# A change to a kernel

A Trainium2 kernel in raw Bass. Each change is traced through the code before it is run; then its result is given, and at the end why.

## The inputs

The reference program's inputs, by name, type and shape:

~~~text
x: float32 [12500, 256]
src: int32 [200000]
dst: int32 [200000]
edge_weight1: float32 [200000, 1]
L0_gnn_Wq: float32 [256, 256]
L0_gnn_Wk: float32 [256, 256]
L0_gnn_Wv: float32 [256, 256]
L0_gnn_Wp: float32 [256, 256]
L0_gnn_bp: float32 [256]
L0_gnn_ln1_g: float32 [256]
L0_gnn_ln1_b: float32 [256]
L0_gnn_ln2_g: float32 [256]
L0_gnn_ln2_b: float32 [256]
L0_gnn_W1: float32 [256, 1024]
L0_gnn_b1: float32 [1024]
L0_gnn_W2: float32 [1024, 256]
L0_gnn_b2: float32 [256]
L1_gnn_W_lin: float32 [256, 256]
L1_gnn_b_lin: float32 [256]
L1_gnn_W_gat: float32 [256, 256]
L1_gnn_attn_l: float32 [8, 32]
L1_gnn_attn_r: float32 [8, 32]
L1_gnn_gat_bias: float32 [256]
~~~

## The kernel

This version passes the check below. Parts that the changes do not touch are left out, as marked.

~~~python
from contextlib import ExitStack
import concourse.bass as bass
from concourse import mybir
F32 = mybir.dt.float32
I32 = mybir.dt.int32
ALU = mybir.AluOpType
ACT = mybir.ActivationFunctionType
AXX = mybir.AxisListType.X
P = 128
N, D, H, E = 12500, 256, 8, 200000
HD = D // H
FFN = 4 * D
# ... lines 13 to 16 left out
NSPAN = -(-E // SPAN)
ST = 8
CH = 2 * ST
RW = CH + 1
# ... lines 21 to 28 left out
BIG = 1.0e30
# ... lines 30 to 37 left out
class Chain:
    def __init__(self, eng, sem, per):
        self.eng, self.sem, self.per, self.k, self.n = eng, sem, per, 0, 0
    def start(self, n):
        self.k, self.n = 0, n
    def did(self, ins):
        ins.then_inc(self.sem, 1)
        self.k += 1
    def sync(self):
        self.eng.wait_ge(self.sem, self.n * self.per + self.k)
    def seq(self, ins):
        self.did(ins)
        self.sync()
    def end(self):
        assert self.k == self.per, (self.k, self.per)
class Blk:
    def __init__(self, n, layer):
        self.n, self.layer, self.c = n, layer, n + layer * NB
        self.par, self.tri, self.half = n % 2, n % 3, n // 2
        self.live = 0 <= n < NB
# ... lines 58 to 84 left out
def build(nc, x, last, edges, span_src, Wq, Wk, Wv, Wp, bp, g1, b1n, g2, b2n, W1, b1, W2, b2,
          Wl, bl, Wg, al, ar, gb, out):
    ctx = ExitStack()
    with ctx:
        def sb(name, shape, dt=F32):
            return ctx.enter_context(nc.sbuf_tensor(name, shape, dt))
# ... lines 91 to 102 left out
        ident = sb("ident", [P, P])
        ones = sb("ones", [P, P])
# ... lines 105 to 126 left out
        qs = sb("qs", [P, ST, D])
        erq = sb("erq", [P, ST, H])
        oh = sb("oh", [P, 3, CH, P])
        oht = sb("oht", [P, 2, 4, P])
        oh0 = sb("oh0", [P, 2, 2])
        prod = sb("prod", [P, 2, 2, D])
        absd = sb("absd", [P, 2, 4, P])
        ev = sb("ev", [P, 4, 2, HV])
        acc = sb("acc", [P, 2, ST, HV])
# ... lines 136 to 154 stand in the diff
        bank = [ctx.enter_context(nc.psum_tensor(f"bank{i}", [P, 512], F32)) for i in range(8)]
        used = [0]
        def carve(n):
            a = used[0]
            used[0] += n
            assert used[0] <= GW
            return Gf[:, a:a + n]
        st = sb("st", [P, 4, 6])
        mv = sb("mv", [P, 4, 2])
# ... lines 164 to 206 left out
        cmpe = [ev[:, :, :, :].rearrange("p a k n -> p (a k n)")[:, c * NT:(c + 1) * NT] for c in range(LC)]
        S_ = {}
        for name in """const_made gather_free stats_made setup_loaded path_dve path_pe w_loaded
            q_x0 q_x1 q_x2 q_x3 q_dve q_rstd q_relu q_tr q_hT q_mm q_ka q_st0 q_st1 q_st2 q_st3 q_vq
            rec_ld rec_f slots sel_made x_mm x_cp fields mask_made er_made tables span_rdy rows_rdy
            m_w m_wge m_acc m_h m_x m_dve0 m_dve1 m_dve2 m_var1 m_var2 m_var3 m_rs1 m_rs2 m_rs3
            m_tr0 m_tr1 m_tr2 m_cp0 m_cp1 m_cp2 m_mm0 m_mm1 m_mm2 m_w1 m_gelu f_tr f_cp f_mm f_w
            m_sxm m_sh2 m_sft m_rdacc m_fo m_xmb f_neg0 f_lin m_xb m_hb m_h1b f_in0 f_in1 f_in2 f_in3 f_in4 f_in5 f_max f_rec f_att f_bias f_pos f_neg f_out f_st0 f_st1 f_st2""".split():
            S_[name] = sem(name)
# ... lines 216 to 222 stand in the diff
        gat = [[sem(f"gat{p}_{s}") for s in range(ST)] for p in range(2)]
        def gathered(layer, m):
            return 32 * (m // (2 * ST) + 1 + layer * len(range(m % (2 * ST), NSPAN, 2 * ST)))
        def ohs_made(B, s):
# ... lines 227 to 233 stand in the diff
        def hc(ap):
            return ap.rearrange("p (h c) -> p h c", h=H)
        def hv(ap):
            return ap.rearrange("p (h w) -> p h w", h=H)
        @block.sync
        def _(sp):
            sp.dma_start(last_i[:, :], last.rearrange("(p c) -> p c", c=LC)).then_inc(S_["setup_loaded"], 16)
            sp.dma_start(last_row, last.rearrange("(o n) -> o n", o=1)).then_inc(S_["setup_loaded"], 16)
            for w, src in ((w_v, Wv), (w_kq[:, :, 0:D], Wk), (w_kq[:, :, D:2 * D], Wq)):
# ... lines 243 to 280 left out
            def spans_of(layer, b):
                base = layer * (NSPAN + 1)
                return nc.values_load_multi_w_load_instructions(
                    ready_rows[layer][:, b * ST:(b + 1) * ST], engines=[mybir.EngineType.SP], min_val=base + 1,
                    max_val=base + NSPAN + 1)[1]
# ... lines 286 to 288 left out
            def q_phase():
# ... lines 290 to 298 left out
                for par in range(2):
                    sp.wait_ge(acs[0][par], 32 * (NB // 2))
# ... lines 301 to 331 left out
            def dst_rows(B, s, n):
                p, r = step_at(B, s - ST)
                if p.live:
# ... lines 335 to 351 left out
            for par in range(2):
                sp.wait_ge(acs[1][par], 32 * (NB // 2))
# ... lines 354 to 358 left out
                sp.dma_start(fin_xm[k], xm_tab[bass.ds(t * P, P), :]).then_inc(S_[f"f_in{k}"], 16)
                sp.dma_start(fin_h[k], h2t_tab[bass.ds(t * P, P), :]).then_inc(S_[f"f_in{k}"], 16)
            for t in range(NT):
                f_load(t)
            for k in range(3):
                sp.wait_ge(S_[f"f_st{k}"], 16 * len(range(k, NT, 3)))
        @block.gpsimd
        def _(pool):
            cm = S_["const_made"]
# ... lines 368 to 374 stand in the diff
                      allow_small_or_imprecise_dtypes=True).then_inc(cm, 1)
            pool.iota(steps[:, :], [[1, NS]], base=0, channel_multiplier=0,
                      allow_small_or_imprecise_dtypes=True).then_inc(cm, 1)
            pool.iota(spanid[:, :], [[1, LC]], base=0, channel_multiplier=LC,
                      allow_small_or_imprecise_dtypes=True).then_inc(cm, 1)
            pool.iota(span_row[:, :], [[P, LC]], base=0, channel_multiplier=1,
                      allow_small_or_imprecise_dtypes=True).then_inc(cm, 1)
            def rstd(k, ready, n, done):
# ... lines 383 to 389 stand in the diff
                tab = (kv_tab, ft_tab)[layer]
                for m in range(NSPAN + LAND[layer]):
                    if m < NSPAN:
                        old = m - SLOTS[layer]
                        if old >= 0:
                            if old % ST == 0:
                                free = nc.values_load_multi_w_load_instructions(
                                    free_row[0:1, old:min(old + ST, NSPAN)], engines=[mybir.EngineType.Pool],
                                    min_val=layer * NS + 1, max_val=layer * NS + NS)[1]
                            pool.wait_ge(E_["ev_made"], free[old % ST])
# ... lines 400 to 420 left out
            def m_turn(t):
                if on(2, t):
                    pool.wait_ge(S_["m_dve1"], M1 * (t - 2) + M1)
                    wait(pool, S_["m_dve2"], M2 * (t - 3) + 1)
                    pool.tensor_tensor(h1b, h1, v_b2, ALU.add).then_inc(S_["m_h1b"], 1)
# ... lines 426 to 428 left out
                if on(2, t):
                    pool.wait_ge(S_["m_x"], 16 * (t - 1))
                    wait(pool, S_["m_dve2"], M2 * (t - 3) + 5)
                    pool.tensor_tensor(xb, xt, v_b2n, ALU.add).then_inc(S_["m_xb"], 1)
                if on(0, t):
                    pool.wait_ge(S_["m_h"], 16 * (t + 1))
                    wait(pool, S_["m_dve1"], M1 * (t - 1) + 1)
                    pool.tensor_tensor(hb, ht, v_bp, ALU.add).then_inc(S_["m_hb"], 1)
                if on(3, t):
                    pool.wait_ge(S_["m_dve2"], M2 * (t - 3) + 5)
                    wait(pool, S_["m_sxm"], 16 * (t - 3))
                    pool.tensor_tensor(xmb, xm, v_blr, ALU.add).then_inc(S_["m_xmb"], 1)
            m_turns(pool, m_turn)
            pool.wait_ge(S_["m_sxm"], 16 * NT)
            pool.wait_ge(S_["m_sh2"], 16 * NT)
            pool.wait_ge(S_["m_sft"], 16 * NT)
            pool.wait_ge(S_["tables"], 9)
            gathers(1)
            for t in range(NT):
                pool.wait_ge(S_["f_att"], t + 1)
                wait(pool, S_["f_neg"], t - 2)
                pool.tensor_tensor(fin_b[t % 3], fin_a[t % 3], v_gb, ALU.add).then_inc(S_["f_bias"], 1)
        @block.scalar
# ... lines 452 to 458 stand in the diff
                    act.wait_ge(S_["q_dve"], QN * (t + 1))
                    wait(act, S_[f"q_st{a}"], 48 * laps[0])
                    act.activation(hts[a], qns[a], ACT.Relu).then_inc(S_["q_relu"], 1)
                if not isinstance(t, int) or 1 <= t <= NT:
                    act.wait_ge(S_["q_tr"], t)
                    wait(act, S_["q_mm"], t - 4)
                    copy(hTs[b], bank[b % 2][:, 0:D], S_["q_hT"])
                if not isinstance(t, int) or t >= 2:
                    act.wait_ge(S_["q_mm"], t - 1)
                    wait(act, S_[f"q_st{c}"], 48 * laps[2])
                    copy(kvos[c][:, 0:D], bank[2 + c % 2][:, 0:D], S_["q_ka"])
                    act.activation(qos[c], bank[2 + c % 2][:, D:2 * D], ACT.Copy,
                                   scale=float(HD) ** -0.5).then_inc(S_["q_ka"], 1)
                if isinstance(t, int) and t < 6:
                    step_records(t)
            def step_records(e):
                o = (dsts, prevs, bms)[e // 2]
# ... lines 476 to 481 stand in the diff
            tiles(act, q_turn)
            def distances(B, g):
                for k in range(4):
                    act.activation(absd[:, g % 2, k, :], lane[:, :], ACT.Abs, scale=-1.0,
                                   bias=dloc[:, B.n, 4 * g + k:4 * g + k + 1]).then_inc(E_["ohd"], 1)
            def onehots(B, g):
                act.wait_ge(E_["ohd"], 16 * B.c + 4 * g + 4)
                act.activation(oh[:, B.tri, 4 * g:4 * g + 4, :].rearrange("p c n -> p (c n)"),
                               absd[:, g % 2, :, :].rearrange("p c n -> p (c n)"), ACT.Relu, scale=-1.0,
                               bias=ones[:, 0:1]).then_inc(E_["oh_made"], 1)
            def turned(B, g):
                act.wait_ge(E_["oht_tr"], B.c * 4 + g + 1)
                if g == 2:
                    act.wait_ge(E_["oh0_made"], 2 * B.c + 2)
                copy(oht[:, g % 2, :, :].rearrange("p c n -> p (c n)"), bank[0][:, :], E_["oht_cp"])
            def first_node(B):
                act.wait_ge(E_["oht_cp"], ohs_made(B, 0) if B.layer else B.c * 4 + 1)
                copy(oh0[:, B.par, 0:1], oht[:, 0, 0, 0:1], E_["oh0_made"])
                act.activation(oh0[:, B.par, 1:2], oht[:, 0, 0, 0:1], ACT.Identity, scale=-1.0,
                               bias=ones[:, 0:1]).then_inc(E_["oh0_made"], 1)
            def link_rows(B):
# ... lines 503 to 532 stand in the diff
                act.wait_ge(E_["dmade"], B.c + 1)
                act.activation(ex[:, B.par, :], df[:, :], ACT.Exp).then_inc(E_["ex_made"], 1)
            def sum_store(layer, B, h):
                act.wait_ge(E_["accd"], B.c * ST + 4 * h + 4)
                r = (2 * B.n + h) * 4 * P
                act.dma_start(sums[r:r + 4 * P, :].rearrange("(p j) w -> p j w", j=4),
                              acc[:, B.par, 4 * h:4 * h + 4, :]).then_inc(acs[layer][B.par], 16)
            def er_rows(B, s):
                v = act.value_load(tile_row[0:1, bass.ds(B.n * ST + s, 1)], min_val=0, max_val=NT - 1)
                act.wait_ge(E_["qexp"], (B.c - 1) * ST + s + 1)
                copy(erq[:, s, :], er_all[:, bass.ds(v * H, H)], S_["er_made"])
            def edge_phase(layer):
                def turn(B):
                    A = B.on(-1)
                    for s in range(ST):
                        if s == 1 and A.live:
                            row_values(A)
                        if s == 2 and A.live:
                            rescale(A)
                        if s == 4 and A.live:
                            factors(A)
                        if s == 4 and B.live:
                            link_rows(B)
                        if s == 6 and B.live:
                            links(B)
                            if B.on(1).live:
                                first_node(B.on(1))
                        if s % 2 == 0:
                            C, r = step_at(B, s + 4)
                            if C.live and layer == 0:
                                turned(C, r // 2)
                            C, r = step_at(B, s + 6)
                            if C.live:
                                distances(C, r // 2)
                        else:
                            C, r = step_at(B, s + 5)
                            if C.live:
                                onehots(C, r // 2)
                        C, r = step_at(B, s - 15)
                        if C.live and r % 4 == 3:
                            sum_store(layer, C, r // 4)
                        if layer == 1:
                            C, r = step_at(B, s + 4)
                            if C.live:
                                er_rows(C, r)
                        if s == 1 and A.live:
                            entering(A)
                            carried(A)
                        if s == 3 and A.live:
                            weights(A)
# ... lines 583 to 597 left out
            def m_turn(t):
                if on(2, t):
                    act.wait_ge(S_["m_tr1"], t - 1)
                    copy(h1T, bank[4][:, 0:D], S_["m_cp1"])
# ... lines 602 to 608 left out
                if on(0, t):
                    act.wait_ge(S_["m_tr0"], t + 1)
                    copy(atT, bank[4][:, 0:D], S_["m_cp0"])
                if on(3, t):
# ... lines 613 to 616 left out
                    act.activation(h2T, bank[5][:, 0:D], ACT.Relu).then_inc(S_["m_cp2"], 1)
                if isinstance(t, int) and t == 0:
                    folded()
            def folded():
                for c in range(2):
                    act.activation(blr[:, c * P:(c + 1) * P], ones[:, :], ACT.Copy,
                                   scale=v_bl[:, c:c + 1]).then_inc(S_["f_cp"], 1)
                act.wait_ge(S_["f_tr"], 1)
                copy(w_lt, bank[6][:, :], S_["f_cp"])
                act.wait_ge(S_["f_mm"], 1)
                for b, w in ((5, w_lge[:, 0, :]), (7, w_lge[:, 1, :]), (3, v_lge)):
                    copy(w, bank[b][:, 0:D + 2 * H], S_["f_w"])
            m_turns(act, m_turn)
            edge_phase(1)
            act.activation(neg, ident[:, :], ACT.Copy, scale=-1.0).then_inc(S_["f_neg0"], 1)
            for t in range(NT + 3):
                if t < NT:
# ... lines 634 to 636 left out
                    act.activation(fin_p[t % 3], fin_b[t % 3], ACT.Relu).then_inc(S_["f_pos"], 1)
                    act.activation(fin_n[t % 3], fin_b[t % 3], ACT.Relu, scale=-0.01).then_inc(S_["f_neg"], 1)
                if t >= 3:
                    u = t - 3
                    rows = min(P, N - u * P)
                    act.wait_ge(S_["f_out"], u + 1)
                    act.dma_start(out[u * P:u * P + rows, :], fin_o[u % 3][0:rows, :]).then_inc(S_[f"f_st{u % 3}"], 16)
        @block.tensor
        def _(pe):
            def mm(o, a, r, first=True, end=True):
# ... lines 647 to 653 stand in the diff
                for k in range(2):
                    mm(bank[4 + k][:, 0:half], ones[:, :], cmp_[c][:, k * half:(k + 1) * half],
                       c == 0, c == LC - 1)
                m = mm(bank[6][:, 0:NT], ones[:, :], cmpe[c], c == 0, c == LC - 1)
            m.then_inc(S_["path_pe"], 1)
            pe.wait_ge(S_["w_loaded"], 48)
            def q_turn(t, slots, laps):
                _, b, c = slots
                if not isinstance(t, int) or 1 <= t <= NT:
                    pe.wait_ge(S_["q_relu"], t)
                    wait(pe, S_["q_hT"], t - 2)
                    tr(bank[b % 2][:, 0:P], hts[b][:, 0:P])
                    tr(bank[b % 2][:, P:D], hts[b][:, P:D]).then_inc(S_["q_tr"], 1)
                if not isinstance(t, int) or t >= 2:
# ... lines 668 to 670 left out
                    for k in range(2):
                        mm(bank[2 + c % 2][:, :], hTs[c][:, k * P:(k + 1) * P], w_kq[:, k, :], k == 0, k == 1)
                    for k in range(2):
                        m = mm(bank[4 + c % 2][:, 0:D], hTs[c][:, k * P:(k + 1) * P], w_v[:, k, :], k == 0, k == 1)
# ... lines 675 to 677 left out
            def step_records(e):
# ... lines 679 to 682 left out
                for j in range(LC):
                    w = min(P, NS - j * P)
                    o = bank[6 + j // 4][:, j % 4 * P:j % 4 * P + w]
                    if j:
                        mm(o, rec[:, j - 1, e * P:(e + 1) * P], sel[:, j - 1, P:P + w], True, False)
                    m = mm(o, rec[:, j, e * P:(e + 1) * P], sel[:, j, 0:w], j == 0, True)
                m.then_inc(S_["x_mm"], 1)
            tiles(pe, q_turn)
            def turns(B, g):
                pe.wait_ge(E_["oh_made"], B.c * 4 + g + 1)
                wait(pe, E_["oht_cp"], B.c * 4 + g)
                for k in range(4):
                    m = tr(bank[0][:, k * P:(k + 1) * P], oh[:, B.tri, 4 * g + k, :])
                m.then_inc(E_["oht_tr"], 1)
            def spread(layer, B, s):
# ... lines 698 to 710 left out
                for k in range(2):
                    if layer == 0:
                        m = mm(bank[2 + s % 2][:, k * D:(k + 1) * D], oht[:, (s // 2) % 2, 2 * (s % 2) + k, :], qs[:, s, :])
                    else:
                        m = mm(bank[2 + s % 2][:, k * H:(k + 1) * H], ohs[s][:, k * P:(k + 1) * P], erq[:, s, :])
                m.then_inc(E_["qexp"], 1)
            def agg(B, s):
                pe.wait_ge(E_["ev_made"], B.c * ST + s + 1)
                o = sums_bank(B, s)
                mm(o, oh[:, B.tri, 2 * s, :], ev[:, s % 4, 0, :], True, False)
                mm(o, oh[:, B.tri, 2 * s + 1, :], ev[:, s % 4, 1, :], False, True).then_inc(E_["agg"], 1)
            def scores_turned(B):
                pe.wait_ge(E_["smade"], B.c + 1)
# ... lines 724 to 742 stand in the diff
            def edge_phase(layer):
                def turn(B):
                    A = B.on(-1)
                    for s in range(ST):
                        if s == 0 and A.live:
                            scores_turned(A)
                        if s % 2 == 0 and layer == 0:
                            C, r = step_at(B, s + 4)
                            if C.live:
                                turns(C, r // 2)
                        C, r = step_at(B, s + 2)
                        if C.live:
                            spread(layer, C, r)
                        C, r = step_at(B, s - 12)
                        if C.live:
                            agg(C, r)
                        if s == 0 and A.live:
                            row_values(A)
                        if s == 1 and A.live:
# ... lines 762 to 769 stand in the diff
                for g in range(2 if layer == 0 else 0):
                    turns(z, g)
                for s in range(2):
# ... lines 773 to 778 stand in the diff
                def turned(b, at_, src, done):
                    tr(bank[b][:, at_:at_ + P], src[:, 0:P])
                    tr(bank[b][:, at_ + P:at_ + D], src[:, P:D]).then_inc(done, 1)
                def product(o, a, w, done):
                    for c in range(2):
                        m = mm(o, a[:, c * P:(c + 1) * P], w[:, c, :], c == 0, c == 1)
                    m.then_inc(done, 1)
                if on(2, t):
                    pe.wait_ge(S_["m_dve1"], M1 * (t - 2) + M1)
# ... lines 788 to 794 left out
                if on(2, t):
                    u = t - 2
                    pe.wait_ge(S_["m_cp1"], u + 1)
                    for f in range(FC):
                        for c in range(2):
                            m = mm(bank[2 + f // 4][:, (f % 4) * P:(f % 4 + 1) * P],
# ... lines 801 to 806 left out
                if on(2, t):
                    wait(pe, S_["m_dve2"], M2 * (u - 1) + 1)
                    for f in range(FC):
                        pe.wait_ge(S_["m_gelu"], FC * u + f + 1)
                        m = mm(bank[1][:, 0:D], gT[:, f * P:(f + 1) * P], w_2[:, f, :], f == 0, f == FC - 1)
# ... lines 812 to 821 left out
            def folded(product):
                for j in range(2):
                    for i in range(2):
                        m = tr(bank[6][:, (2 * j + i) * P:(2 * j + i + 1) * P], w_l[:, i, j * P:(j + 1) * P])
# ... lines 826 to 828 left out
                for i, b in ((0, 5), (1, 7)):
                    for j in range(2):
                        mm(bank[b][:, 0:D + 2 * H], w_lt[:, (2 * j + i) * P:(2 * j + i + 1) * P], w_ge[:, j, :],
# ... lines 832 to 836 left out
            for t in range(NT):
                k = t % FR
                o = bank[t % 3][:, 0:D]
                pe.wait_ge(S_[f"f_in{k}"], 48 * (t // FR + 1))
                wait(pe, S_["f_out"], t - 2)
                for c in range(2):
                    mm(o, fin_h[k][:, c * P:(c + 1) * P], w_l[:, c, :], c == 0, False)
                mm(o, ident[:, :], fin_xm[k], False, False)
                pe.wait_ge(S_["f_neg"], t + 1)
                mm(o, neg, fin_n[t % 3], False, True).then_inc(S_["f_lin"], 1)
# ... lines 847 to 861 stand in the diff
            c0.seq(V.tensor_copy(last_f[:, :], last_t[:, :]))
            c0.seq(V.tensor_tensor(last_s[:, :], last_f[:, :], spanid[:, :], ALU.add))
            for c in range(LC):
                V.tensor_scalar(cmp_[c], steps[:, :], last_s[:, c:c + 1], None,
                                ALU.is_gt).then_inc(S_["path_pe"], 1)
                V.tensor_scalar(cmpe[c], steps[:, 0:NT], last_f[:, c:c + 1], None,
                                ALU.is_ge).then_inc(S_["path_pe"], 1)
            dve.wait_ge(S_["path_pe"], 2 * LC + 1)
            half = NS // 2
            for k in range(2):
                c0.seq(V.tensor_tensor(tile_of[:, k * half:(k + 1) * half], steps[:, k * half:(k + 1) * half],
                                       bank[4 + k][:, 0:half], ALU.subtract))
            c0.seq(V.memset(same[:, 0:1], 0.0))
            c0.seq(V.tensor_tensor(same[:, 1:NS], tile_of[:, 1:NS], tile_of[:, 0:NS - 1], ALU.is_equal))
            c0.seq(V.tensor_tensor(endf[:, :], bank[6][0:1, 0:NT], steps[0:1, 0:NT], ALU.add))
            c0.seq(V.tensor_copy(endstep[:, :], endf[:, :]))
            c0.seq(V.tensor_scalar(endq[:, :], endstep[:, :], 2, None, ALU.logical_shift_right))
            c0.seq(V.scalar_tensor_tensor(endstep[:, :], endq[:, :], 4.0 * P - 4.0, endstep[:, :], ALU.mult, ALU.add))
            for k in range(2):
                c0.seq(V.tensor_copy(span_of[:, k * half:(k + 1) * half], bank[4 + k][:, 0:half]))
# ... lines 882 to 886 left out
            cq = Chain(dve, S_["q_dve"], QN)
            def q_turn(t, slots, laps):
                if not isinstance(t, int) or t < NT:
# ... lines 890 to 893 left out
                    cq.seq(V.bn_stats(st[:, 0, :], xts[a]))
                    dve.sem_inc(S_["stats_made"], 1)
                    cq.seq(V.bn_aggr(mv[:, 0, :], st[:, 0, :]))
                    V.tensor_scalar(vr[:, 0:1], mv[:, 0, 1:2], EPS, None, ALU.add).then_inc(S_["q_rstd"], 1)
                    dve.wait_ge(S_["q_rstd"], 2 * t + 2)
                    cq.did(V.tensor_scalar(qns[a], xts[a], mv[:, 0, 0:1], vr[:, 1:2],
                                           ALU.subtract, ALU.mult))
                    cq.end()
# ... lines 902 to 909 left out
            def fields(k):
                if k == 0:
                    dve.wait_ge(S_["x_cp"], 12)
                    V.tensor_tensor(lks[:, :, :], dsts, prevs, ALU.not_equal).then_inc(S_["fields"], 1)
                    V.scalar_tensor_tensor(dlocs[:, :, :], tile_of[:, :].unsqueeze(2).to_broadcast([P, NS, 2]), -float(P),
                                           dsts, ALU.mult, ALU.add).then_inc(S_["fields"], 1)
                else:
                    dve.wait_ge(S_["fields"], k + 1)
                if k == 0:
                    for layer in range(2):
# ... lines 920 to 922 left out
                        V.tensor_scalar(ready_rows[layer], span_of[r:r + 1, :], 1.0 + layer * (NSPAN + 1), None,
                                        ALU.add).then_inc(S_["tables"], 1)
                    V.tensor_scalar(last_row, last_row, 7, None, ALU.logical_shift_right).then_inc(S_["tables"], 1)
                if k == 1:
# ... lines 927 to 929 left out
                    V.scalar_tensor_tensor(free_row, last_row[:, 0:NSPAN], 1.0, steps[0:1, 0:NSPAN],
                                           ALU.add, ALU.add).then_inc(S_["tables"], 1)
                    V.tensor_scalar(tile_of[:, :], tile_of[:, :], float(P), span_row[:, 0:1],
                                    ALU.mult, ALU.add).then_inc(S_["slots"], 1)
# ... lines 934 to 940 left out
                if k == 3:
                    dve.wait_ge(S_["slots"], 5)
                    V.scalar_tensor_tensor(slot_rows[0], span_of[32:33, :], 2.0 * WIDTH[0], slot_rows[0],
                                           ALU.mult, ALU.add).then_inc(S_["tables"], 1)
                if k == 1:
                    V.scalar_tensor_tensor(mtv, dlocs[:, :, :], -float(P - 1), dlocs[:, :, :],
                                           ALU.add, ALU.mult).then_inc(S_["fields"], 1)
                if k == 2:
                    V.tensor_scalar(mtv, mtv, 0.0, -BIG, ALU.is_gt, ALU.mult).then_inc(S_["fields"], 1)
                if k == 3:
                    V.tensor_tensor(bms[:, :, :], bms[:, :, :], mtv, ALU.add).then_inc(S_["fields"], 1)
            def masks():
                V.tensor_scalar(free_row, free_row, float(NS), None, ALU.add).then_inc(S_["tables"], 1)
                V.scalar_tensor_tensor(bms[:, :, :], dlocs[:, :, :], -float(P - 1), dlocs[:, :, :],
                                       ALU.add, ALU.mult).then_inc(S_["mask_made"], 1)
                dve.wait_ge(S_["mask_made"], 1)
                V.tensor_scalar(bms[:, :, :], bms[:, :, :], 0.0, -BIG, ALU.is_gt, ALU.mult).then_inc(S_["mask_made"], 1)
# ... lines 958 to 972 left out
            def reduce(B, s):
                dve.wait_ge(E_["prodd"], B.c * ST + s + 1)
                V.tensor_reduce(hc(sred[:, :])[:, :, 2 * s:2 * s + 2].rearrange("p h c -> p c h"),
                                prod[:, s % 2, :, :].rearrange("p k (h w) -> p k h w", h=H), AXX,
                                ALU.add).then_inc(E_["redd"], 1)
            def scores(layer, B):
# ... lines 979 to 982 left out
                V.tensor_tensor(hc(S[:, :]), hc((sred, slk)[layer][:, :]),
                                bm[:, B.n, :].unsqueeze(1).to_broadcast([P, H, CH]),
                                ALU.add).then_inc(E_["smade"], 1)
            def el_er(B, s, at):
                dve.wait_ge(S_["rows_rdy"], B.c * ST + s + 1)
                dve.wait_ge(E_["qexp"], B.c * ST + s + 1)
                V.tensor_tensor(hc(sred[:, :])[:, :, 2 * s:2 * s + 2], step_rows(1, at)[:, :, HV:FTW].rearrange("p c h -> p h c"),
                                bank[2 + s % 2][:, 0:2 * H].rearrange("p (c h) -> p h c", h=H),
                                ALU.add).then_inc(E_["sadd"], 1)
            def members(B, s):
                dve.wait_ge(qld[s], 16 * (NB + B.n + 1))
                p, r = step_at(B, s - ST)
                if p.live:
# ... lines 996 to 1000 left out
            def leaky(B):
                dve.wait_ge(E_["sadd"], 9 * B.n + 8)
                V.scalar_tensor_tensor(slk[:, :], sred[:, :], 0.2, sred[:, :],
                                       ALU.mult, ALU.max).then_inc(E_["sadd"], 1)
            def chunk_scans(B):
                dve.wait_ge(E_["s_tr"], B.c + 1)
                dve.wait_ge(E_["ats_made"], B.c + 1)
                V.tensor_tensor_scan(scan1[:, :], ats[:, 0:P], bank[6][:, 1:P + 1], -BIG,
                                     ALU.add, ALU.max).then_inc(E_["scan_a"], 1)
# ... lines 1010 to 1027 stand in the diff
                                     ALU.add, ALU.max).then_inc(E_["scan_b"], 1)
                dve.wait_ge(E_["scan_b"], 2 * B.c + 1)
                V.tensor_tensor_scan(scan2[:, P:0:-1], ats[:, P:0:-1], scan1[:, P - 1::-1],
                                     bank[7][:, 385:386], ALU.add, ALU.max).then_inc(E_["scan_b"], 1)
            def below_maximum(B):
                dve.wait_ge(E_["m_tr"], B.c + 1)
                V.tensor_tensor(df[:, :], S[:, :], bank[6][:, 2 * P:3 * P],
                                ALU.subtract).then_inc(E_["dmade"], 1)
            def rescaled(B):
                dve.wait_ge(E_["rm_made"], B.c + 1)
                if B.n:
                    dve.wait_ge(E_["accd"], B.c * ST)
                V.tensor_tensor(hv(accr[:, :]), hv(acc[:, 1 - B.par, ST - 1, :]),
                                rm[:, B.par, :].unsqueeze(2).to_broadcast([P, H, HD + 1]),
                                ALU.mult).then_inc(E_["resc"], 1)
            def weigh(layer, B, s, at):
                if s == 0:
                    dve.wait_ge(E_["ex_made"], B.c + 1)
                val = step_rows(0, at)[:, :, KVW - HV:KVW] if layer == 0 else step_rows(1, at)[:, :, 0:HV]
                V.tensor_tensor(ev[:, s % 4, :, :].rearrange("p k (h w) -> p k h w", h=H),
                                val.rearrange("p k (h w) -> p k h w", h=H),
                                hc(ex[:, B.par, :])[:, :, 2 * s:2 * s + 2].rearrange("p h k -> p k h")
                                .unsqueeze(3).to_broadcast([P, 2, H, HD + 1]),
                                ALU.mult).then_inc(E_["ev_made"], 1)
            def add(layer, B, s):
                dve.wait_ge(E_["agg"], B.c * ST + s + 1)
                if s:
                    prev = acc[:, B.par, s - 1, :]
                    dve.wait_ge(E_["accd"], B.c * ST + s)
                else:
                    prev = accr[:, :]
                    dve.wait_ge(E_["resc"], B.c + 1)
                    wait(dve, acs[layer][B.par], 32 * B.half)
                V.scalar_tensor_tensor(acc[:, B.par, s, :], prev, same[:, B.n * ST + s:B.n * ST + s + 1], sums_bank(B, s),
                                       ALU.mult, ALU.add).then_inc(E_["accd"], 1)
            def edge_phase(layer):
                def turn(B):
                    A = B.on(-1)
                    first = B.n * ST
                    now = slots(layer, first) if B.live else None
                    lo, hi = max(first - 12, 0), min(first - 4, NS)
                    then = slots(layer, min(lo, NS - ST)) if lo < hi else None
                    for s in range(ST):
                        V_, v = step_at(B, s - 12)
                        W_, w = step_at(B, s - 14)
                        if B.live:
# ... lines 1074 to 1078 left out
                        if layer == 1 and C.live:
                            members(C, r)
                        if s == 3 and A.live:
                            below_maximum(A)
                        if s == 6 and A.live:
                            rescaled(A)
                        if V_.live:
                            weigh(layer, V_, v, then[first + s - 12 - min(lo, NS - ST)])
                        if s == 0 and A.live:
                            chunk_scans(A)
                        if s == 2 and A.live:
                            whole_scans(A)
                        if B.live:
# ... lines 1092 to 1095 left out
                        if s == 1 and A.live:
                            row_scans(A)
                        if W_.live:
                            add(layer, W_, w)
                        if s == 7 and B.live:
# ... lines 1101 to 1106 left out
            fresh(c0)
# ... lines 1108 to 1111 left out
            c1 = Chain(dve, E_["init1"], 99)
            c1.start(0)
            c1.seq(V.memset(fo[:, 0:HV], 1.0))
            def attention():
                for c in range(2):
                    for k, v in enumerate((v_al, v_ar)):
                        c1.seq(V.tensor_tensor(wtmp, w_ge[:, c, 0:D], v, ALU.mult))
                        c1.seq(V.tensor_reduce(w_ge[:, c, D + k * H:D + (k + 1) * H], hv(wtmp), AXX, ALU.add))
                dve.sem_inc(S_["m_wge"], 1)
            def stats(ch, k, src):
                ch.seq(V.bn_stats(st[:, k, :], src))
                dve.sem_inc(S_["stats_made"], 1)
                ch.seq(V.bn_aggr(mv[:, k, :], st[:, k, :]))
                V.tensor_scalar(vr[:, 2 * k:2 * k + 1], mv[:, k, 1:2], EPS, None, ALU.add).then_inc(S_[f"m_var{k}"], 1)
            def centre(ch, k, src, g, dst):
                ch.seq(V.scalar_tensor_tensor(dst, src, mv[:, k, 0:1], g, ALU.subtract, ALU.mult))
            def scale(ch, k, src, b, dst, n):
                dve.wait_ge(S_[f"m_rs{k}"], n + 1)
                ch.seq(V.scalar_tensor_tensor(dst, src, vr[:, 2 * k + 1:2 * k + 2], b, ALU.mult, ALU.add))
            def m_turn(t):
                if on(0, t):
                    ch = Chain(dve, S_["m_dve0"], M0)
                    ch.start(t)
                    dve.wait_ge(S_["m_acc"], 16 * (t + 1))
                    ch.seq(V.tensor_scalar(den[:, 0:H], hv(at_in)[:, :, HD], 1e-30, None, ALU.max))
                    ch.seq(V.reciprocal(den[:, H:2 * H], den[:, 0:H]))
                    wait(dve, S_["m_tr0"], t)
                    V.tensor_tensor(hv(at), hv(at_in)[:, :, 0:HD],
                                    den[:, H:2 * H].unsqueeze(2).to_broadcast([P, H, HD]),
                                    ALU.mult).then_inc(S_["m_rdacc"], 1)
                    ch.end()
                if on(3, t):
                    u = t - 3
                    ch = Chain(dve, S_["m_dve2"], M2)
                    ch.start(u)
                    dve.wait_ge(S_["m_mm1"], u + 1)
                    dve.wait_ge(S_["m_h1b"], u + 1)
                    ch.seq(V.tensor_tensor(z, bank[1][:, 0:D], h1b, ALU.add))
                    stats(ch, 2, z)
                    centre(ch, 2, z, v_g2, z2)
                if on(4, t):
                    dve.wait_ge(S_["m_mm2"], t - 3)
                    wait(dve, S_["m_sft"], 16 * (t - 4))
                    V.tensor_tensor(hv(fo[:, 0:HV])[:, :, 0:HD], hv(bank[7][:, 0:D]), hv(v_lge[:, 0:D]),
                                    ALU.add).then_inc(S_["m_fo"], 1)
                    V.tensor_tensor(fo[:, HV:FTW], bank[7][:, D:D + H], v_lge[:, D:D + H],
                                    ALU.add).then_inc(S_["m_fo"], 1)
                    V.tensor_tensor(er_all[:, bass.ds((t - 4) * H, H)], bank[7][:, D + H:D + 2 * H],
                                    v_lge[:, D + H:D + 2 * H], ALU.add).then_inc(S_["m_fo"], 1)
                if on(3, t):
                    dve.wait_ge(S_["m_xb"], u + 1)
                    wait(dve, S_["m_xmb"], u)
                    scale(ch, 2, z2, xb, xm, u)
                    stats(ch, 3, xm)
                if isinstance(t, int) and t == 1:
                    masks()
                if on(1, t):
                    c1_ = Chain(dve, S_["m_dve1"], M1)
# ... lines 1170 to 1172 left out
                    c1_.did(V.tensor_tensor(y, bank[0][:, 0:D], hb, ALU.add))
                if on(3, t):
                    dve.wait_ge(S_["m_rs3"], u + 1)
                    wait(dve, S_["m_tr2"], u)
                    ch.seq(V.tensor_scalar(h2, xm, mv[:, 3, 0:1], vr[:, 7:8], ALU.subtract, ALU.mult))
                    ch.end()
                if on(1, t):
# ... lines 1180 to 1184 left out
                    scale(c1_, 1, y2, v_b1n, h1, t - 1)
                    c1_.end()
# ... lines 1187 to 1193 left out
            def f_turn(t):
# ... lines 1195 to 1198 left out
                if t >= 3:
# ... lines 1200 to 1202 left out
                    V.tensor_tensor(fin_o[u % 3], fin_p[u % 3], bank[u % 3][:, 0:D], ALU.add).then_inc(S_["f_out"], 1)
                if t < NT:
# ... lines 1205 to 1208 left out
                    V.tensor_tensor(hv(fin_a[t % 3]), src[:, :, 0:HD],
                                    d[:, H:2 * H].unsqueeze(2).to_broadcast([P, H, HD]), ALU.mult).then_inc(S_["f_att"], 1)
# ... lines 1211 to 1241 left out
~~~

## The check

Each version is built for the chip and then run in the instruction-level simulator with its race detector on. The run must end, and the outputs must be finite and agree with the reference within bounds. A version can fail by a data race, a semaphore race, a deadlock, NaN or inf, wrong values, a read of memory that it has not written, or a refusal by the build. The simulator fills memory that was never written with NaN and refuses most reads of bytes that still belong to an earlier tile. The race detector takes semaphore waits and drains, with what follows from them, as order. Queue order serves between TensorE's matmuls and transposes, except in the row-tile case below; on another engine it does not order a compute instruction's write after an earlier compute instruction's read, whatever the distance. It also counts as data races, when nothing orders them, two engines on one PSUM bank and 32-partition quadrant, reads included; two matmuls from different row tiles of one tiling mode into one bank and quadrant; and two Pool instructions in which different Q7 cores both read or both write the same 16 partitions, the cores being counted from each operand's start partition. A wait on an engine's compute instruction covers its earlier compute instructions. Most reads of SBUF or PSUM bytes last written under another tensor's name are refused, padding included.

## Change 1, to the kernel above

~~~diff
--- before.py
+++ after.py
@@ -136,19 +136,22 @@
         accr = sb("accr", [P, HV])
         arep = sb("arep", [P, P])
         ats = sb("ats", [P, P + 1])
-        wa = sb("wa", [P, 1])
+        wa = sb("wa", [P, 3])
         sred = sb("sred", [P, P])
         slk = sb("slk", [P, P])
         S = sb("S", [P, P])
-        scan1 = sb("scan1", [P, P])
-        scan2 = sb("scan2", [P, P + 1])
-        wlf = sb("wlf", [1, 3, H * RW + 1])
-        U = sb("U", [1, H * RW + 1])
-        Y = sb("Y", [1, H * RW + 1])
-        ct = sb("ct", [1, H])
-        xy = sb("xy", [1, 2, P])
-        rx = sb("rx", [1, H])
-        rexp = sb("rexp", [1, H])
+        scan1_0 = sb("scan1", [P, P + 1])
+        scan1, last_0 = scan1_0[:, 0:P], scan1_0[:, P - 1:P + 1]
+        scan2_0 = sb("scan2", [P, P + 2])
+        scan2, first_0 = scan2_0[:, 1:P + 2], scan2_0[:, 0:2]
+        anti = sb("anti", [P, P])
+        minus_first = sb("minus_first", [2, P])
+        plus_second = sb("plus_second", [2, P])
+        wv = sb("wv", [2, 2, H * RW + 1])
+        uy = sb("uy", [2, H * RW])
+        xy = sb("xy", [2, 2, P])
+        rx = sb("rx", [P, H])
+        rexp = sb("rexp", [P, H])
         rm = sb("rm", [P, 2, H])
         df = sb("df", [P, P])
         ex = sb("ex", [P, 2, P])
@@ -216,7 +219,7 @@
         E_ = {}
         for name in """arep_made pat ats_made ohd oh_made oht_tr
             oht_cp oh0_made qexp prodd redd sadd smade s_tr scan_a rows_mm rows_cp row carried xy_cp cols_mm scan_b rx_made
-            r_exp r_mm rm_made m_tr dmade ex_made ev_made agg accd resc init0 init1""".split():
+            r_exp r_mm rm_made m_tr signs dmade ex_made ev_made agg accd resc init0 init1""".split():
             E_[name] = sem(name)
         qld = [sem(f"qld{s}") for s in range(ST)]
         acs = [[sem(f"acs{layer}{p}") for p in range(2)] for layer in range(2)]
@@ -227,7 +230,6 @@
             return 4 * NB + B.n * ST + s + 1
         def sums_bank(B, s):
             return bank[(4, 5, 1)[(B.c * ST + s) % 3]][:, 0:HV]
-        ROW = 3
         M0, M1, M2 = 2, 5, 8
         QN = 3
         block = ctx.enter_context(nc.Block())
@@ -368,7 +370,10 @@
             pool.memset(ident[:, :], 0.0).then_inc(cm, 1)
             pool.memset(ones[:, :], 1.0).then_inc(cm, 1)
             pool.memset(mhalf[:, :], -0.5).then_inc(cm, 1)
-            pool.wait_ge(cm, 3)
+            pool.memset(anti[:, :], 0.0).then_inc(cm, 1)
+            pool.wait_ge(cm, 4)
+            pool.affine_select(out=anti[:, :], in_=anti[:, :], compare_op=ALU.not_equal, fill=1.0,
+                               base=1 - P, pattern=[[1, P]], channel_multiplier=1).then_inc(cm, 1)
             pool.affine_select(out=ident[:, :], in_=ident[:, :], compare_op=ALU.not_equal, fill=1.0,
                                base=0, pattern=[[-1, P]], channel_multiplier=1).then_inc(cm, 1)
             pool.iota(lane[:, :], [[1, P]], base=0, channel_multiplier=0,
@@ -383,7 +388,7 @@
                 pool.wait_ge(ready, n + 1)
                 pool.tensor_tensor(vr[:, 2 * k + 1:2 * k + 2], vr[:, 2 * k:2 * k + 1], mhalf[:, :],
                                    ALU.pow).then_inc(done, 1)
-            pool.wait_ge(cm, 8)
+            pool.wait_ge(cm, 10)
             with pool.Fori(0, NT) as t:
                 rstd(0, S_["q_rstd"], 2 * t, S_["q_rstd"])
             def gathers(layer):
@@ -452,7 +457,7 @@
         def _(act):
             def copy(o, i_, s):
                 act.activation(o, i_, ACT.Copy).then_inc(s, 1)
-            act.wait_ge(S_["const_made"], 8)
+            act.wait_ge(S_["const_made"], 10)
             def q_turn(t, slots, laps):
                 a, b, c = slots
                 if not isinstance(t, int) or t < NT:
@@ -476,6 +481,9 @@
                 act.wait_ge(S_["x_mm"], e + 1)
                 copy(o[:, 0:512, e % 2], bank[6][:, :], S_["x_cp"])
                 copy(o[:, 512:NS, e % 2], bank[7][:, 0:NS - 512], S_["x_cp"])
+            act.activation(minus_first[0:2, :], ident[0:2, 0:1].to_broadcast([2, P]), ACT.Copy,
+                           scale=-1.0).then_inc(E_["signs"], 1)
+            copy(plus_second[0:2, :], ident[0:2, 1:2].to_broadcast([2, P]), E_["signs"])
             for c in range(LC):
                 act.wait_ge(S_["rec_ld"], 16 * LC)
                 copy(rec[:, c, 0:4 * P], reci[:, c, 0:4 * P], S_["rec_f"])
@@ -503,30 +511,29 @@
                 act.activation(hc(arep[:, :]), lk[:, B.n, :].unsqueeze(1).to_broadcast([P, H, CH]), ACT.Copy,
                                scale=-BIG).then_inc(E_["arep_made"], 1)
             def factors(B):
-                act.wait_ge(E_["r_mm"], B.c + 1)
+                act.wait_ge(E_["r_exp"], B.c + 1)
                 act.wait_ge(E_["oh0_made"], 2 * B.c + 2)
-                act.activation(rm[:, B.par, :], bank[7][:, 392:392 + H], ACT.Identity, scale=oh0[:, B.par, 0:1],
+                act.activation(rm[:, B.par, :], rexp[:, :], ACT.Identity, scale=oh0[:, B.par, 0:1],
                                bias=oh0[:, B.par, 1:2]).then_inc(E_["rm_made"], 1)
             def carried(B):
-                copy(wlf[0:1, 1, 0:H * RW].rearrange("p (h c) -> p h c", c=RW)[:, :, 0],
-                     U[0:1, 0:H * RW].rearrange("p (h c) -> p h c", c=RW)[:, :, CH], E_["carried"])
+                copy(wv[0:1, 1, 0:H * RW].rearrange("p (h c) -> p h c", c=RW)[:, :, 0],
+                     uy[0:1, :].rearrange("p (h c) -> p h c", c=RW)[:, :, CH], E_["carried"])
             def links(B):
                 act.wait_ge(E_["pat"], B.c + 1)
                 act.activation(ats[:, 0:P], bank[7][:, 0:P], ACT.Copy,
-                               accum_out=wa[:, 0:1]).then_inc(E_["ats_made"], 1)
+                               accum_out=wa[:, 1:2]).then_inc(E_["ats_made"], 1)
             def row_values(B):
                 act.wait_ge(E_["rows_mm"], B.c + 1)
-                copy(wlf[0:1, :, 1:].rearrange("p q (h c) -> p q h c", c=RW)[:, :, :, 0:CH],
-                     bank[7][0:1, 0:3 * P].rearrange("p (q h c) -> p q h c", q=3, c=CH), E_["rows_cp"])
+                copy(wv[0:2, :, 1:].rearrange("p q (h c) -> p q h c", c=RW)[:, :, :, 0:CH],
+                     bank[7][0:2, 0:2 * P].rearrange("p (q h c) -> p q h c", q=2, c=CH), E_["rows_cp"])
             def entering(B):
-                act.wait_ge(E_["row"], ROW * B.c + 2)
-                copy(xy[0:1, 0, :].rearrange("p (h c) -> p h c", c=CH),
-                     U[0:1, 0:H * RW].rearrange("p (h c) -> p h c", c=RW)[:, :, 0:CH], E_["xy_cp"])
-                copy(xy[0:1, 1, :].rearrange("p (h c) -> p h c", c=CH),
-                     Y[0:1, 1:].rearrange("p (h c) -> p h c", c=RW)[:, :, 1:RW], E_["xy_cp"])
+                act.wait_ge(E_["row"], B.c + 1)
+                before = uy[0:2, :].rearrange("p (h c) -> p h c", c=RW)[:, :, 0:CH]
+                copy(xy[0:2, 0, :].rearrange("p (h c) -> p h c", c=CH), before, E_["xy_cp"])
+                copy(xy[0:2, 1, :].rearrange("p (h c) -> p h c", c=CH), before[:, ::-1, ::-1], E_["xy_cp"])
             def rescale(B):
-                act.wait_ge(E_["row"], ROW * B.c + 3)
-                act.activation(rx[:, :], ct[:, :], ACT.Relu).then_inc(E_["rx_made"], 1)
+                act.wait_ge(E_["r_mm"], B.c + 1)
+                act.activation(rx[:, :], bank[7][:, 392:392 + H], ACT.Relu).then_inc(E_["rx_made"], 1)
                 act.wait_ge(E_["rx_made"], B.c + 1)
                 act.activation(rexp[:, :], rx[:, :], ACT.Exp, scale=-1.0).then_inc(E_["r_exp"], 1)
             def weights(B):
@@ -647,7 +654,7 @@
                 return nc.tensor.matmul(o, a, r, start=first, stop=end)
             def tr(o, i_):
                 return nc.tensor.transpose(o, i_, ident[:, :])
-            pe.wait_ge(S_["const_made"], 8)
+            pe.wait_ge(S_["const_made"], 10)
             pe.wait_ge(S_["path_pe"], 2 * LC)
             half = NS // 2
             for c in range(LC):
@@ -724,19 +731,21 @@
                 tr(bank[6][:, 1:P + 1], S[:, :]).then_inc(E_["s_tr"], 1)
             def row_values(B):
                 pe.wait_ge(E_["scan_a"], 2 * B.c + 2)
-                for q, v in enumerate((wa[:, 0:1], scan1[:, P - 1:P], scan2[:, 0:1])):
-                    m = tr(bank[7][0:1, q * P:(q + 1) * P], v)
+                for q, (ahead, back) in enumerate(((wa[:, 1:3], wa[:, 0:2]), (last_0, first_0))):
+                    mm(bank[7][0:2, q * P:(q + 1) * P], ahead, ident[:, :], True, False)
+                    m = mm(bank[7][0:2, q * P:(q + 1) * P], back, anti[:, :], False, True)
                 m.then_inc(E_["rows_mm"], 1)
             def columns(B):
                 pe.wait_ge(E_["xy_cp"], 2 * B.c + 2)
-                nc.tensor.transpose(bank[7][:, 384:385], xy[0:1, 0, :], ident[0:1, 0:1])
-                nc.tensor.transpose(bank[7][:, 385:386], xy[0:1, 1, :], ident[0:1, 0:1]).then_inc(E_["cols_mm"], 1)
+                mm(bank[7][:, 384:385], xy[0:2, 0, :], ident[0:2, 0:1])
+                mm(bank[7][:, 385:386], xy[0:2, 1, :], ident[0:2, 1:2]).then_inc(E_["cols_mm"], 1)
+                mm(bank[7][:, 392:392 + H], minus_first[0:2, :],
+                   uy[0:2, :].rearrange("p (h c) -> p h c", c=RW)[:, :, 0], True, False)
+                mm(bank[7][:, 392:392 + H], plus_second[0:2, :],
+                   uy[0:2, H * RW - 1::-RW], False, True).then_inc(E_["r_mm"], 1)
             def maxima_turned(B):
                 pe.wait_ge(E_["scan_b"], 2 * B.c + 2)
                 tr(bank[6][:, 2 * P:3 * P], scan2[:, 1:P + 1]).then_inc(E_["m_tr"], 1)
-            def rescale(B):
-                pe.wait_ge(E_["r_exp"], B.c + 1)
-                mm(bank[7][:, 392:392 + H], ones[0:1, :], rexp[0:1, :]).then_inc(E_["r_mm"], 1)
             def links_turned(B):
                 pe.wait_ge(E_["arep_made"], B.c + 1)
                 tr(bank[7][:, 0:P], arep[:, :]).then_inc(E_["pat"], 1)
@@ -762,8 +771,6 @@
                             columns(A)
                         if s == 2 and A.live:
                             maxima_turned(A)
-                        if s == 3 and A.live:
-                            rescale(A)
                         if s == 5 and B.live:
                             links_turned(B)
                 z = Blk(0, layer)
@@ -773,6 +780,7 @@
                     spread(layer, z, s)
                 for b in range(NB + 2):
                     turn(Blk(b, layer))
+            pe.wait_ge(E_["signs"], 2)
             edge_phase(0)
             pe.wait_ge(S_["m_w"], 16 * 18)
             def m_turn(t):
@@ -847,15 +855,18 @@
         @block.vector
         def _(dve):
             V = nc.vector
-            dve.wait_ge(S_["const_made"], 8)
+            dve.wait_ge(S_["const_made"], 10)
             dve.wait_ge(S_["setup_loaded"], 32)
             def fresh(ch):
-                ch.did(V.memset(wlf[:, :, :], -BIG))
+                ch.did(V.memset(wv[:, :, :], -BIG))
                 ch.did(V.memset(bank[6][:, 0:1], -BIG))
                 ch.seq(V.memset(acc[:, 1, ST - 1, :], 0.0))
             c0 = Chain(dve, E_["init0"], 99)
             c0.start(0)
             c0.did(V.memset(ats[:, P:P + 1], 0.0))
+            c0.did(V.memset(wa[:, :], 0.0))
+            c0.did(V.memset(scan1_0[:, P:P + 1], 0.0))
+            c0.did(V.memset(scan2_0[:, 0:1], 0.0))
             for kvo in kvos:
                 c0.did(V.memset(kvo[:, D:KVW], 1.0))
             c0.seq(V.tensor_scalar(last_t[:, :], last_i[:, :], 7, None, ALU.logical_shift_right))
@@ -1010,18 +1021,9 @@
                 V.tensor_tensor_scan(scan2[:, P::-1], ats[:, P::-1], bank[6][:, P::-1], -BIG,
                                      ALU.add, ALU.max).then_inc(E_["scan_a"], 1)
             def row_scans(B):
-                r = Chain(dve, E_["row"], ROW)
-                r.start(B.c)
                 dve.wait_ge(E_["rows_cp"], B.c + 1)
-                w_, l_, f_ = [wlf[0:1, q, :] for q in range(3)]
-                n = H * RW
-                r.did(V.tensor_tensor_scan(U[0:1, 0:n], w_[:, 0:n], l_[:, 0:n], -BIG, ALU.add, ALU.max))
-                r.seq(V.tensor_tensor_scan(Y[0:1, n:0:-1], w_[:, n:0:-1], f_[:, n:0:-1], -BIG,
-                                           ALU.add, ALU.max))
-                u_ = U[0:1, 0:n].rearrange("p (h c) -> p h c", c=RW)
-                y_ = Y[0:1, 1:].rearrange("p (h c) -> p h c", c=RW)
-                r.did(V.tensor_tensor(ct[:, :], y_[:, :, 0], u_[:, :, 0], ALU.subtract))
-                r.end()
+                V.tensor_tensor_scan(uy[0:2, :], wv[0:2, 0, 0:H * RW], wv[0:2, 1, 0:H * RW], -BIG,
+                                     ALU.add, ALU.max).then_inc(E_["row"], 1)
             def whole_scans(B):
                 dve.wait_ge(E_["cols_mm"], B.c + 1)
                 V.tensor_tensor_scan(scan1[:, :], ats[:, 0:P], bank[6][:, 1:P + 1], bank[7][:, 384:385],
~~~

### Trace

1. The hunks.
- Buffers: `wa` becomes [P,3]. `scan1_0` [P,P+1] gives views `scan1`, `last_0`. `scan2_0` [P,P+2] gives `scan2`, `first_0`. New are `anti`, `minus_first`, `plus_second`, `wv`, `uy`. `xy` has 2 partitions; `rx`, `rexp` are [P,H].
- Semaphore `signs` is added and `ROW` removed.
- Pool: memset and `affine_select` on `anti`; all four `const_made` waits go from 8 to 10.
- Act: two `signs` writes; `factors` reads `rexp`; `carried`, `links`, `row_values`, `entering` use the two-row layout; `rescale` reads `bank[7][:, 392:400]`.
- PE: `row_values` is 4 matmuls into `bank[7][0:2, 0:256]`; `columns` is 4 matmuls into columns 384, 385, 392:400; PE `rescale` is removed; a wait on `signs` is added.
- DVE: new memsets; `row_scans` is one scan into `uy`.

2. Is 10 the full `const_made` count? Increments: 4 memsets, 2 `affine_select`, 4 iotas (`lane`, `steps`, `spanid`, `span_row`) give 10. `pool.wait_ge(cm, 4)` stands between the memsets and both selects. The count agrees. The select expression is `1 - P + p + j`, zero at j = 127 − p, so `anti` is the reversal matrix.

3. Are the new names written before they are read? `minus_first` and `plus_second` are written by Act after its wait for 10, and PE waits `signs >= 2`. The `wa` memset and the zero columns `scan1_0[:, 128]`, `scan2_0[:, 0]` are in chain `c0`, whose later `seq` waits cover them. `wv` is fully set by `fresh`. `uy[0:2, :]` (136 columns) is written whole by the scan before `row` rises. `rx`, `rexp` are written on all 128 partitions. No unwritten byte is read.

4. Do the values match the old ones? With `wa` = [0, w, 0], ahead = [w, 0] and back = [0, w]: row 0 = w, row 1 = w reversed. For q=1, `last_0` = [scan1 last, 0] and `first_0` = [0, scan2 first], so row 0 = last, row 1 = first reversed.
- Layout: `wv[.., 1 + 17h + c]`, with separators of −BIG at index 17h. `uy[0]` equals the old `U`.
- Row 1 at index 1+17h'+c' holds chunk (7−h', 15−c'). Then `xy[1,1,(h,c)] = uy[1, 17(7−h) + 15−c]`, the state after chunk (h, c+1). For c=15 it is the separator. The old `y_[h, c+1]` means the same.
- Columns 392+h hold −`uy[0, 17h]` + `uy[1, 135 − 17h]`. As 135 − 17h = 17(7−h)+16, this is the state after chunk (h,0), the old `ct`. The slice runs 135 down to 16, which is 8 elements.
- `carried` writes partition 0 only, so partition 1 keeps −BIG. Values reach about 1e30 times small counts, and zero times those stays finite. The arithmetic holds.

5. Do the accumulation groups clash? Each pair (start, then accumulate) is issued back to back. The Trainium skill, PSUM — Partial Sum Buffer, states that a first matmul clears the written-bits, not the data, and that matmuls complete in program order. Columns 384 and 385 keep their data when the 392 group starts. All operands start at partition 0 and are fp32 SBUF. Whether the builder accepts the negative step in the moving operand is not stated by the Trainium skill; no verdict rests on it.

6. Semaphore counts for block c: `row` now rises by 1 per block and `entering` waits c+1. `r_mm`, `cols_mm`, `r_exp`, `rows_mm` each rise by 1 per block, waits c+1. For c=0 all are 1, for c=5 they are 6. The cycle test: PE s=1 `columns` needs `xy_cp`, Act s=1 `entering` needs `row`, DVE s=1 needs `rows_cp`, Act s=1 `row_values` needs PE s=0. No cycle forms.

7. Bank 7 within one block, after `columns(A)`. The PE lines are:
`mm(bank[7][:, 385:386], ...).then_inc(E_["cols_mm"], 1)`, followed by two more matmuls into `bank[7][:, 392:392 + H]`, the last incrementing `r_mm`.
DVE `whole_scans` begins `dve.wait_ge(E_["cols_mm"], B.c + 1)` and reads `bank[7][:, 384:385]` as the scan's initial value on all 128 partitions. The wait covers PE up to the second matmul only.

8. Does any other wait order DVE's read after matmuls three and four? DVE between s=1 and `whole_scans` at s=2: `add` waits `agg` for step s−14 issued at s=1, which PE issued two steps earlier. `weigh` has an Act wait only at v=0, which falls at s=4. At s=2 `qexp` for step 2 came from PE's `spread` at s=0. PE's next increments after `columns` are at s=2, `spread` of step 4. Lines 1074 to 1078 and 1092 to 1095 are left out. In the printed lines DVE never waits on `r_mm`. So PE writes bank 7, all four quadrants (M=128), while DVE reads it, from block c=0 on. The PSUM page states that different columns of one bank and quadrant still collide, and the check counts this as a data race.

9. A second pair on bank 7: Act `rescale(A)` at s=2 waits only `r_mm` and reads columns 392:400. DVE's two scans in `whole_scans` read columns 384 and 385 at s=2. Act's earlier DVE wait is `row`, which precedes these scans; DVE's wait `cols_mm` implies only `xy_cp`. Neither is ordered after the other, and the check counts read against read. In the old code PE's write to 392 came at s=3 behind `maxima_turned`'s wait `scan_b >= 2c+2`, and Act read it at s=4 behind `r_mm`. Removing PE `rescale` removed that ordering.

10. Remaining places. `carried` writes `wv` after the scan read it: Act's wait on `row` in `entering` orders it. The next scan's write to `uy` waits `rows_cp`, which covers Act's earlier reads; PE's new reads of `uy` precede `rows_mm` of the next block, which `rows_cp` follows. `links_turned` at s=5 overwrites `bank[7][:, 0:P]` behind `arep_made` from Act s=4, after `rescale`, and behind `scan_b`. `factors` waits `r_exp` on its own engine. These close. Space grows by roughly 1.5 KiB per partition (`anti`, two sign tiles) and shrinks by about 1.1 KiB (`wlf`, `U`, `Y`, less the new `wv`, `uy`); the total cannot be formed.

11. Forecast. Counts, initial writes and values hold. Two unordered pairs on bank 7 remain, both present in the first live block of layer 0: PE's writes to 392:400 against DVE's read of column 384 (step 8), then Act's read against DVE's reads (step 9). The second needs no assumption about timing of PE and has no printed wait either way. The expected first failure is a PSUM bank conflict reported as a data race; a refusal of the reversed matmul operand is a lesser possibility.

Verdict before the run: it fails with a data race (chance of passing: 7 in 100).

### Result

The version failed with a data race.

~~~text
PsumBankConflict: PSUM bank conflict (core 0): DVE READ(bank7) and the earlier PE WRITE(bank7) both use PSUM bank 7, partitions 0-31, and nothing orders them: the earlier instruction is PE instruction #749 and engine DVE is only synchronized with PE instructions through #747.
Prior Instruction I-101944 :  PE Matmult out=[dt.float32@bank7_set+392:[[512, 128], [1, 8]]] in=[dt.float32@uy_set+135:[[136, 2], [-17, 8]], dt.float32@plus_second_set:[[128, 2], [1, 128]]] start_tensor_calc=False stop_tensor_calc=True tile_size=(32, 128) tile_position=(0, 0)  update:S[r_mm]++1
Current Instruction I-123237 : DVE TensorScalarPtr wait:S[cols_mm]>=1 out=[dt.float32@scan1_set:[[129, 128], [1, 128]]] in=[dt.float32@ats_set:[[129, 128], [1, 128]], dt.float32@bank7_set+384:[[512, 128], [1, 1]], dt.float32@bank6_set+1:[[512, 128], [1, 128]]] op0=AluOpType.add reverse0=False op1=AluOpType.max reverse1=False apply_transpose=False is_tensor_scalar_addr=False is_scalar_tensor_tensor=True is_tensor_tensor_scan=True negate_second_output=False  update:S[scan_b]++1
~~~

## Trying a fix

Steps 7 and 8 found this: PE #749, the `plus_second` matmul, writes `bank7` columns 392 to 399 while DVE's scan reads column 384, synchronized only through #747 by `cols_mm`. A repair must put that pair behind `scan_b`; this also closes step 9's Act read.

~~~diff
--- before.py
+++ after.py
@@ -740,11 +740,11 @@
                 mm(bank[7][:, 384:385], xy[0:2, 0, :], ident[0:2, 0:1])
                 mm(bank[7][:, 385:386], xy[0:2, 1, :], ident[0:2, 1:2]).then_inc(E_["cols_mm"], 1)
+            def maxima_turned(B):
+                pe.wait_ge(E_["scan_b"], 2 * B.c + 2)
+                tr(bank[6][:, 2 * P:3 * P], scan2[:, 1:P + 1]).then_inc(E_["m_tr"], 1)
                 mm(bank[7][:, 392:392 + H], minus_first[0:2, :],
                    uy[0:2, :].rearrange("p (h c) -> p h c", c=RW)[:, :, 0], True, False)
                 mm(bank[7][:, 392:392 + H], plus_second[0:2, :],
                    uy[0:2, H * RW - 1::-RW], False, True).then_inc(E_["r_mm"], 1)
-            def maxima_turned(B):
-                pe.wait_ge(E_["scan_b"], 2 * B.c + 2)
-                tr(bank[6][:, 2 * P:3 * P], scan2[:, 1:P + 1]).then_inc(E_["m_tr"], 1)
             def links_turned(B):
                 pe.wait_ge(E_["arep_made"], B.c + 1)
~~~

Both scans finish before `scan_b` reaches 2c+2, so the pair and, through `r_mm`, Act's read come after DVE's reads. Counts stay. `uy` is still read before the next block's `rows_mm`. The new risk is a cycle: Act's `rescale` at s=2 now waits for PE's s=2, whose printed needs come from Act's s=0 and s=1 and DVE's s=2. Left-out waits, or a fault hidden until now, keep some doubt. Chance of passing: 85 in 100.

The patched version passed the check.

The run confirms in the simulator that the pair behind `scan_b` passes; the patched version was not run on a chip. This cures the fault: the move orders the write after both scans and, through `r_mm`, ScalarE's read too. It gives up the overlap of the pair and of `rescale` with the scans. Step 9's pair was not tested alone. That left-out lines add no cycle rests on this run. The sentence that a repair must put the pair behind `scan_b` is too strict: with the pair left in `columns`, a wait on `r_mm` in `whole_scans` and one on `scan_b` in ScalarE's `rescale` would order both pairs as well; that was not run.

## Why change 1 failed

The rule is in the check and in the Trainium skill, PSUM — Partial Sum Buffer: two engines may not use one bank and quadrant unordered, even on different columns.

In the earlier kernel `cols_mm` sat on the last instruction of `columns`, so the wait in `whole_scans` covered all of it. The write to column 392 came in PE's own `rescale`, after the `scan_b` wait in `maxima_turned`.

A run on the chip can go wrong when the accesses meet in time: that page reports a collision error and, mostly, wrong data for the reader.

The trace in hindsight. Steps 7 and 8 decided it. One detail in step 8 is false: "PE's next increments after `columns` are at s=2, `spread` of step 4". In layer 0, `turns` for step 6 comes first at s=2 and increments `oht_tr`; no printed VectorE line waits on it, so the finding stands. Step 8's remark on `qexp` in layer 0 rested on left-out lines; the message shows that they gave no order that covers the last matmul. The doubt of steps 5 and 11 is settled for the build: the reversed operand was accepted. Step 4's values are supported by the patched version in the simulator only.

To carry over. When matmuls into a PSUM bank are added after the instruction that carries the increment another engine waits on, check that each added write is ordered against that engine's accesses to the same bank and quadrant, whatever the columns: either their wait covers the write, or another wait puts the write after them, as in the patch. When a read of the bank moves to an earlier step, check which wait orders it against the other engine's reads.
